# A change to a kernel

A Trainium2 kernel in Tile for eight cores. Each change is traced through the code before it is run; then its result is given, and at the end why.

## The inputs

From the reference program:

~~~python
kernel_name = 'mk_adj_preln_d1_adj_r2_5f6166'
_drawn_inputs = setup_float32
def setup_float32(seed: int=0):
    np.random.seed(seed)
    _w = jnp.asarray
    def _rec_inputs():
        import jax
        import jax.numpy as jnp
        _gk = jax.random.key(0)
        x = 7.22e-05 + 1 * jax.random.normal(jax.random.fold_in(_gk, 1), (64, 128, 1024), jnp.float32)
        _a = jax.random.bernoulli(jax.random.fold_in(_gk, 2), 0.03125, (128, 128))
        _a = jnp.logical_or(_a, jnp.swapaxes(_a, -1, -2))
        _a = jnp.logical_or(_a, jnp.eye(128, dtype=bool))
        _af = _a.astype(jnp.float32)
        _af = _af * jax.random.uniform(jax.random.fold_in(_gk, 3), (128, 128), jnp.float32, 0.05, 0.27663)
        adj = _af
        return (x, adj)
    x, adj = _rec_inputs()
    def _L0_gnn_setup():
        import jax, jax.numpy as jnp
        import numpy as np
        N, B, T = (1024, 16, 128)
        key = jax.random.key(0)
        k1, k2, k3, k4 = jax.random.split(key, 4)
        x = jax.random.normal(k1, (B, T, N), dtype=jnp.float32)
        weight = jax.random.normal(k2, (T, T), dtype=jnp.float32) * (1.0 / np.sqrt(T))
        bias = jax.random.normal(k3, (T,), dtype=jnp.float32) * 0.01
        u = jax.random.uniform(k4, (N * N, 2), dtype=jnp.float32, minval=1e-06, maxval=1.0 - 1e-06)
        gumbel = -jnp.log(-jnp.log(u))
        return {'x': x, 'weight': weight, 'bias': bias, 'gumbel': gumbel}
    _L0_gnn_all = _L0_gnn_setup()
    _L0_gnn_in = {k: v for k, v in _L0_gnn_all.items() if k in ('bias', 'gumbel')}
    del _L0_gnn_all
    return {'x': x, 'adj': adj, 'L0_gnn_bias': _L0_gnn_in['bias'], 'L0_gnn_gumbel': _L0_gnn_in['gumbel']}
def setup_float32(seed=0):
    import zlib
    import numpy as np
    out = dict(_drawn_inputs(seed))
    spreads = {}
    factors = {'L0_gnn_bias': 6.683, 'L0_gnn_gumbel': 5.902}
    for name, (base, spread) in spreads.items():
        noise = np.random.default_rng([zlib.crc32(name.encode()), seed]).standard_normal(out[name].shape)
        drawn = base * np.exp(spread * noise) if base else spread * noise
        out[name] = jnp.asarray(drawn.astype(out[name].dtype))
    for name, factor in factors.items():
        out[name] = (out[name] * factor).astype(out[name].dtype)
    return out
def setup_inputs():
    return {k: jnp.asarray(v).astype(jnp.bfloat16) for k, v in setup_float32(0).items()}
~~~

## The kernel

This version passes the check below.

~~~python
from concourse import mybir
import concourse.bass as bass
from concourse.libnrt import PhysicalAddress, logical_to_physical_core_id, get_dma_mask_from_physical
G = [list(range(8))]
BF = mybir.dt.bfloat16
F32 = mybir.dt.float32
U8 = mybir.dt.uint8
ALU = mybir.AluOpType
ACT = mybir.ActivationFunctionType
NB = 8
def input_shard_spec():
    return {"x": (("core_a", "core_b", "hbm"), None, None)}
def peers(arm):
    rank = arm.logical % 8
    base = arm.logical - rank
    out = []
    for r in range(8):
        pa = PhysicalAddress.from_phys(logical_to_physical_core_id(base + r))
        out.append((pa.pnc, pa.rid, get_dma_mask_from_physical(arm.pa.phys, pa.phys)))
    return rank, out
def kernel(tc, ins, outs):
    nc = tc.nc
    x, wt, bias, gum = ins["x"], ins["adj"], ins["L0_gnn_bias"], ins["L0_gnn_gumbel"]
    out = outs[0]
    Pool = mybir.EngineType.Pool
    SP = mybir.EngineType.SP
    V, S, T, P = nc.vector, nc.scalar, nc.tensor, nc.gpsimd
    with tc.sbuf_pool(name="sbuf", bufs=1) as pool, tc.psum_pool(name="ps", bufs=8) as pp:
        def bank():
            return pp.tile([128, 512], F32, name="bank")
        def tl(shape, dt, name):
            return pool.tile(shape, dt, name=name)
        xs = tl([128, NB, 1024], BF, "xs")
        u = tl([128, NB, 1024], BF, "u")
        xw = tl([128, 8, NB, 128], BF, "xw")
        recv = tl([128, 7, NB, 1024], BF, "recv")
        slot = lambda i, a, b: recv[:, i, a:b, :].rearrange("p a b -> p (a b)")
        gc = slot(0, 0, 2).rearrange("p (k q j c) -> p k q j c", k=8, q=4, c=2)
        gr = slot(0, 2, 4)
        gp = slot(0, 4, 6).rearrange("p (c k d) -> p c k d", c=2, k=8)
        junk, junk2 = slot(1, 0, 1), slot(1, 2, 3)
        dg = slot(1, 1, 2).rearrange("p (b t) -> p b t", b=NB)
        nm8 = [slot(5, c, c + 1).bitcast(U8).rearrange("p (r k d) -> p r k d", r=8, k=2) for c in range(4)]
        nmb = slot(6, 0, 8).rearrange("p (k n) -> p k n", k=8)
        a2a = tl([128, 8, 128], BF, "a2a")
        hs = tl([128, 8, 128], BF, "hs")
        xnt = tl([128, 128], BF, "xnt")
        xno = tl([128, 128], BF, "xno")
        xna = tl([128, 8, 128], BF, "xna")
        nmo = tl([128, 8, 128], BF, "nmo")
        nmo8 = tl([128, 8, 128], U8, "nmo8")
        adjo = tl([128, 8, 128], BF, "adjo")
        ngd = tl([128, 8, 128], F32, "ngd")
        ngs = tl([128, 8, 128], F32, "ngs")
        cm = ngd
        qt = ngd[:].rearrange("p k d -> p (k d)").rearrange("p (a b) -> p a b", a=2)
        wo = tl([128, 8, 128], BF, "wo")
        wsd = tl([128, 4, 8, 32], BF, "wsd")
        wa = [tl([128, 8, 8, 32], BF, f"wa{q}") for q in range(4)]
        drow = tl([128, 128], F32, "drow")
        q0row = tl([128, 8, 32], F32, "q0row")
        dcol1 = tl([128, 1], F32, "dcol1")
        dcol = tl([128, 8, 1], F32, "dcol")
        idb = tl([128, 128], BF, "idb")
        idn = tl([128, 128], BF, "idn")
        idf = tl([128, 128], F32, "idf")
        onesb = tl([128, 1], BF, "onesb")
        onesf = tl([128, 128], F32, "onesf")
        ebig = tl([128, 128], BF, "ebig")
        wsb = tl([128, 128], BF, "wsb")
        wb = tl([128, NB, 128], BF, "wb")
        bsb = tl([128, 1], F32, "bsb")
        bsbb = tl([128, 1], BF, "bsbb")
        st = tl([128, NB, 2, 6], F32, "st")
        mv = tl([128, NB, 2], F32, "mv")
        rstd = tl([128, NB], F32, "rstd")
        asum = tl([128, NB], F32, "asum")
        nmean = tl([128, NB], F32, "nmean")
        epst = tl([128, 1], F32, "epst")
        sq = tl([128, 128], F32, "sq")
        rn = tl([128, 1], F32, "rn")
        dtmp = tl([128, 128], F32, "dtmp")
        fl = lambda t, a, b: t[:, a:b, :].rearrange("p k d -> p (k d)")
        pid = nc.sync.partition_id()
        pidp = P.partition_id()
        xv = x.rearrange("b t n -> t b n")
        gcp = gum.rearrange("(q k j z m) c -> q j k z (m c)", q=4, k=8, j=32, z=4)
        gvr = gum.rearrange("(i j) c -> i (j c)", j=1024)
        with tc.manual_schedule(), tc.collective(replica_groups=G, shared_outs=[a2a[:], xna[:], dcol[:], q0row[:]] + nm8 + [w[:] for w in wa], sems=12) as cc:
            def bcast(dst, src, i, pat="R p f -> S p R f", **kw):
                return cc.remote_dma_broadcast_einops(dst, src, remote_sem=cc.sems[i], **(kw or dict(repeat=pat)))
            for b in range(NB):
                nc.sync.dma_start(out=xs[:, b, :], in_=xv[:, b, :])
                if b == 1:
                    nc.sync.dma_start(out=wsb[:], in_=wt[:, :])
            for q in range(4):
                nc.sync.dma_start(out=gr[32 * q:32 * q + 32, :], in_=gvr[bass.ds(pid * 32 + q * 256, 32), :])
            for q2 in range(4):
                for q in range(4):
                    nc.sync.dma_start(out=gc[32 * q2:32 * q2 + 32, :, q, :, :].rearrange("p k j c -> p k (j c)"), in_=gcp[q2][:, :, q, bass.ds(pid * 64, 64)])
            nc.sync.dma_start(out=bsbb[:], in_=bias.rearrange("(t o) -> t o", o=1))
            def diag(t, v, base):
                P.memset(t[:], base)
                P.affine_select(out=t[:], in_=t[:], compare_op=ALU.not_equal, fill=v, base=0, pattern=[[-1, 128]], channel_multiplier=1)
            diag(idb, 1.0, 0.0)
            diag(idn, -1.0, 0.0)
            diag(idf, 1.0, 0.0)
            diag(ebig, 1e30, 0.0)
            P.memset(onesb[:], 1.0)
            P.memset(onesf[:], 1.0)
            V.memset(epst[:], 1e-5)
            S.activation(out=rstd[:, 0:1], in_=epst[:], func=ACT.Sqrt)
            h0, h1 = bank(), bank()
            col = lambda t, b: t[:, b:b + 1]
            mean = {}
            def dve_sum(b):
                V.tensor_scalar(out=junk2, in0=xs[:, b, :], scalar1=1.0, scalar2=0.0, op0=ALU.mult, op1=ALU.add, accum_out=col(asum, b))
                V.tensor_scalar(out=col(nmean, b), in0=col(asum, b), scalar1=-1.0 / 1024, scalar2=None, op0=ALU.mult)
                mean[b] = (col(nmean, b), ALU.add)
            def act_sum(b):
                S.activation(out=junk, in_=xs[:, b, :], func=ACT.Identity, accum_out=col(asum, b))
                S.activation(out=col(nmean, b), in_=col(asum, b), func=ACT.Copy, scale=-1.0 / 1024)
                mean[b] = (col(nmean, b), ALU.add)
            def act_sq(b):
                S.activation(out=junk, in_=xs[:, b, :], func=ACT.Square, bias=col(nmean, b), accum_out=mv[:, b, 1:2])
                S.activation(out=col(rstd, b), in_=mv[:, b, 1:2], func=ACT.Sqrt, scale=1.0 / 1024, bias=epst[:])
            def bn(b):
                for h in range(2):
                    V.bn_stats(out=st[:, b, h, :], in_=xs[:, b, 512 * h:512 * h + 512])
                V.bn_aggr(out=mv[:, b, :], in_=st[:, b, :, :])
                mean[b] = (mv[:, b, 0:1], ALU.subtract)
            def act_std(b):
                S.activation(out=col(rstd, b), in_=mv[:, b, 1:2], func=ACT.Sqrt, bias=epst[:])
            def mku(b):
                m, op0 = mean[b]
                V.tensor_scalar(out=u[:, b, :].rearrange("p (r q j) -> p r q j", r=8, q=4), in0=xs[:, b, :].rearrange("p (q r j) -> p r q j", q=4, r=8),
                                scalar1=m, scalar2=0.0, op0=op0, op1=ALU.max)
            def rec(b):
                V.reciprocal(out=col(rstd, b), in_=col(rstd, b))
            def mkdg(b, e):
                e.tensor_scalar(out=dg[:, b, :], in0=idb[:], scalar1=col(rstd, b), scalar2=None, op0=ALU.mult)
            def mkwb(b, e):
                e.tensor_scalar(out=wb[:, b, :], in0=wsb[:], scalar1=col(rstd, b), scalar2=None, op0=ALU.mult)
            def hmm(b):
                for h, hp in ((0, h0), (1, h1)):
                    T.matmul(hp[:], lhsT=dg[:, b, :], rhs=u[:, b, 512 * h:512 * h + 512], start=b == 0, stop=b == NB - 1)
            xwps = {}
            def xwmm(b, h):
                ps = xwps[b, h] = bank()
                for i in range(4):
                    k = 4 * h + i
                    T.matmul(ps[:, 128 * i:128 * i + 128], lhsT=u[:, b, 128 * k:128 * k + 128], rhs=wb[:, b, :], start=i == 0, stop=i == 3)
            def xwev(b, h):
                S.copy(xw[:, 4 * h:4 * h + 4, b, :], xwps[b, h][:].rearrange("p (k o) -> p k o", k=4))
            dve_sum(0)
            act_sq(0)
            mku(0)
            bn(1)
            mku(1)
            act_sum(2)
            act_std(1)
            act_sq(2)
            rec(0)
            bn(3)
            mku(3)
            mku(2)
            rec(1)
            rec(2)
            act_sum(4)
            act_std(3)
            act_sq(4)
            mkdg(0, P)
            mkwb(0, P)
            mkdg(1, P)
            mkdg(2, P)
            mkwb(1, P)
            hmm(0)
            hmm(1)
            xwmm(0, 0)
            xwmm(0, 1)
            hmm(2)
            bn(5)
            mku(5)
            rec(3)
            mku(4)
            rec(4)
            mkdg(3, P)
            mkdg(4, P)
            hmm(3)
            hmm(4)
            xwmm(1, 0)
            xwmm(1, 1)
            act_sum(6)
            act_std(5)
            act_sq(6)
            bn(7)
            mku(7)
            rec(5)
            mkdg(5, V)
            mku(6)
            act_std(7)
            rec(6)
            mkdg(6, V)
            rec(7)
            mkdg(7, V)
            hmm(5)
            hmm(6)
            hmm(7)
            grv = gr.rearrange("p (q r j c) -> p c q r j", q=4, r=8, c=2)
            for c in range(2):
                for q in range(4):
                    P.tensor_copy(gp[:, c, :, 32 * q:32 * q + 32], grv[:, c, q, :, :])
            P.tensor_tensor(out=gp[:, 1, bass.ds(pidp, 1), :], in0=gp[:, 1, bass.ds(pidp, 1), :], in1=ebig[:].unsqueeze(1), op=ALU.subtract)
            V.tensor_copy(fl(hs, 0, 4), h0[:])
            S.copy(fl(hs, 4, 8), h1[:])
            inc = bcast(a2a[:], hs[:], 0, rearrange="R p S f -> S p R f")
            cc.wait_inc(cc.sems[0], inc, acquire=[a2a[:]])
            for b in range(2, 8):
                mkwb(b, V)
            V.tensor_tensor(out=ngd[:].rearrange("p k (q j) -> p k q j", q=4), in0=gc[:, :, :, :, 1], in1=gc[:, :, :, :, 0], op=ALU.subtract)
            gps = [bank(), bank()]
            for k in range(8):
                o = gps[k // 4][:, 128 * (k % 4):128 * (k % 4) + 128]
                T.matmul(o, lhsT=gp[:, 1, k, :], rhs=idb[:], start=k % 4 == 0, stop=False, skip_group_check=True)
                T.matmul(o, lhsT=gp[:, 0, k, :], rhs=idn[:], start=False, stop=k % 4 == 3, skip_group_check=True)
            for h in range(2):
                V.tensor_tensor(out=fl(ngs, 4 * h, 4 * h + 4), in0=gps[h][:], in1=fl(ngd, 4 * h, 4 * h + 4), op=ALU.min)
            for b in (0, 1):
                xwev(b, 0)
                xwev(b, 1)
            sp = bank()
            for r in range(8):
                T.matmul(sp[:, 0:128], lhsT=a2a[:, r, :], rhs=idb[:], start=r == 0, stop=r == 7)
            S.activation(out=sq[:], in_=sp[:, 0:128], func=ACT.Square, accum_out=rn[:])
            S.activation(out=rn[:], in_=rn[:], func=ACT.Sqrt)
            V.tensor_scalar(out=rn[:], in0=rn[:], scalar1=6.4e-11, scalar2=None, op0=ALU.max)
            V.reciprocal(out=rn[:], in_=rn[:])
            V.tensor_scalar(out=xnt[:], in0=sp[:, 0:128], scalar1=rn[:], scalar2=None, op0=ALU.mult)
            xwmm(2, 0)
            npz = bank()
            T.matmul(npz[:, 0:128], lhsT=xnt[:], rhs=idb[:], start=True, stop=True)
            V.tensor_copy(xno[:], npz[:, 0:128])
            inc = bcast(xna[:], xno[:], 1)
            cc.wait_inc(cc.sems[1], inc, acquire=[xna[:]])
            xwev(2, 0)
            for b, h in ((2, 1), (3, 0), (3, 1)):
                xwmm(b, h)
                xwev(b, h)
            sims = [bank(), bank()]
            for k in range(8):
                T.matmul(sims[k // 4][:, 128 * (k % 4):128 * (k % 4) + 128], lhsT=xna[:, k, :], rhs=xno[:], start=k % 4 == 0, stop=k % 4 == 3)
            for c in range(4):
                V.tensor_tensor(out=fl(nmo8, 2 * c, 2 * c + 2), in0=sims[c // 2][:, 256 * (c % 2):256 * (c % 2) + 256], in1=fl(ngs, 2 * c, 2 * c + 2), op=ALU.is_gt)
                inc = bcast(nm8[c].rearrange("p r k d -> p r (k d)"), fl(nmo8, 2 * c, 2 * c + 2), 2 + c)
                S.copy(fl(nmo, 2 * c, 2 * c + 2), fl(nmo8, 2 * c, 2 * c + 2))
            for c in range(4):
                cc.wait_inc(cc.sems[2 + c], inc, acquire=[nm8[c]])
            def mkadj(h):
                V.tensor_tensor(out=fl(adjo, 4 * h, 4 * h + 4), in0=sims[h][:], in1=fl(ngd, 4 * h, 4 * h + 4), op=ALU.is_gt)
            def cast(k, e, a=0, b=8):
                o = nmb[:, k, 128 * a:128 * b].rearrange("p (r d) -> p r d", d=128)
                i = nm8[k // 2][:, a:b, k % 2, :]
                (S.copy if e is S else e.tensor_copy)(o, i)
            mkadj(0)
            for b, h in ((4, 0), (4, 1)):
                xwmm(b, h)
                xwev(b, h)
            for b, h in ((5, 0), (5, 1), (6, 0), (6, 1), (7, 0), (7, 1)):
                xwmm(b, h)
            cast(0, V)
            cast(1, S)
            cast(2, V)
            cast(3, P)
            xwev(5, 0)
            xwev(5, 1)
            cast(4, V)
            cast(5, S)
            cast(6, V)
            cast(7, S, 0, 4)
            cast(7, P, 4, 8)
            mkadj(1)
            for b, h in ((6, 0), (6, 1), (7, 0), (7, 1)):
                xwev(b, h)
            cps = [bank(), bank()]
            for k in range(8):
                for m in range(8):
                    T.matmul(cps[m // 4][:, 128 * (m % 4):128 * (m % 4) + 128], lhsT=nmb[:, k, 128 * m:128 * m + 128], rhs=nmo[:, k, :],
                             start=k == 0 and m % 4 == 0, stop=k == 7 and m % 4 == 3, skip_group_check=True)
            def wquart(a, b):
                for h in range(2):
                    V.tensor_tensor(out=cm[:, 4 * h:4 * h + 4, a:b], in0=cps[h][:].rearrange("p (m d) -> p m d", m=4)[:, :, a:b], in1=adjo[:, 4 * h:4 * h + 4, a:b], op=ALU.mult)
            def wsend(q):
                return bcast(wa[q][:].rearrange("p r k j -> p r (k j)"), wsd[:, q, :, :].rearrange("p k j -> p (k j)"), 7 + q)
            wquart(0, 32)
            S.activation(out=wsd[:, 0, :, :], in_=cm[:, :, 0:32], func=ACT.Square)
            incq = wsend(0)
            wquart(32, 128)
            S.activation(out=wo[:], in_=cm[:], func=ACT.Square)
            dpc = bank()
            for k in range(8):
                T.matmul(dpc[:, 0:1], lhsT=wo[:, k, :], rhs=onesb[:, 0:1], start=k == 0, stop=k == 7)
            S.activation(out=dcol1[:], in_=dpc[:, 0:1], func=ACT.Sqrt)
            V.tensor_scalar(out=dcol1[:], in0=dcol1[:], scalar1=1.0, scalar2=None, op0=ALU.max)
            V.reciprocal(out=dcol1[:], in_=dcol1[:])
            V.scalar_tensor_tensor(out=dcol1[:], in0=dpc[:, 0:1], scalar=1.5, in1=dcol1[:], op0=ALU.is_gt, op1=ALU.mult)
            inc = bcast(dcol[:], dcol1[:], 6)
            cc.wait_inc(cc.sems[6], inc, acquire=[dcol[:]])
            V.tensor_scalar(out=dtmp[:], in0=idf[:], scalar1=dcol1[:], scalar2=None, op0=ALU.mult)
            dp = bank()
            T.matmul(dp[:, 0:128], lhsT=onesf[:], rhs=dtmp[:], start=True, stop=True)
            S.copy(drow[:], dp[:, 0:128])
            inc = bcast(q0row[:], drow[:, 0:32], 11)
            cc.wait_inc(cc.sems[11], inc, acquire=[q0row[:]])
            cc.wait_inc(cc.sems[7], incq, acquire=[wa[0][:]])
            def wscale(q, ks, e):
                for k in ks:
                    if e is S:
                        S.activation(out=wa[q][:, :, k, :], in_=wa[q][:, :, k, :], func=ACT.Copy, scale=dcol[:, k, :])
                    else:
                        V.tensor_scalar(out=wa[q][:, :, k, :], in0=wa[q][:, :, k, :], scalar1=dcol[:, k, :], scalar2=None, op0=ALU.mult)
            wscale(0, (0, 1, 3, 4, 6), V)
            wscale(0, (2, 5, 7), S)
            for q in range(1, 4):
                db = drow[:, 32 * q:32 * q + 32].unsqueeze(1).broadcast_to([128, 8, 32])
                V.tensor_tensor(out=wsd[:, q, :, :], in0=wo[:, :, 32 * q:32 * q + 32], in1=db, op=ALU.mult)
                wsend(q)
            for q in range(1, 4):
                cc.wait_inc(cc.sems[7 + q], incq, acquire=[wa[q][:]])
            V.tensor_copy(bsb[:], bsbb[:])
            res = u[:].rearrange("p b n -> p (b n)").rearrange("p (q b n) -> p q b n", q=4, b=NB)
            q0b = q0row[:].rearrange("p r j -> p (r j)").unsqueeze(1).broadcast_to([128, 2, 256])
            for q in range(4):
                for bp in range(4):
                    ps = bank()
                    for i in range(2):
                        for k in range(8):
                            T.matmul(ps[:, 256 * i:256 * i + 256], lhsT=xw[:, k, 2 * bp + i, :], rhs=wa[q][:, :, k, :], start=i == 0 and k == 0, stop=i == 1 and k == 7, skip_group_check=True)
                    xo = xs[:, 2 * bp:2 * bp + 2, 256 * q:256 * q + 256]
                    pin = ps[:].rearrange("p (b n) -> p b n", b=2)
                    if q == 0:
                        tt = qt[:, bp % 2, :].rearrange("p (b n) -> p b n", b=2)
                        V.tensor_tensor(out=tt, in0=pin, in1=q0b, op=ALU.mult)
                        pin = tt
                    V.scalar_tensor_tensor(out=res[:, q, 2 * bp:2 * bp + 2, :], in0=pin, scalar=bsb[:, 0:1], in1=xo, op0=ALU.add, op1=ALU.add)
                    if bp == 1 and q < 3:
                        wscale(q + 1, (0, 1, 3, 4, 6), V)
                        wscale(q + 1, (2, 5, 7), S)
        pieces = [(0, 0, 2), (0, 2, 4), (0, 4, 6), (0, 6, 8)] + [(q, h, h + 4) for q in range(1, 4) for h in (0, 4)]
        NP = len(pieces)
        rv = recv[:].rearrange("p r b n -> p r (b n)").rearrange("p r (q b n) -> p r q b n", q=4, b=NB)
        def view(t, q, a, b):
            return t[:, q, a:b, :]
        with tc.collective(replica_groups=G, shared_outs=[recv[:]], sems=7 * NP) as cc:
            for arm in tc.SwitchCoreId([Pool], n=128):
                rank, ps = peers(arm)
                p = ps[0]
                if rank != 0:
                    for i, pc in enumerate(pieces):
                        cc.remote_dma(view(rv[:, rank - 1], *pc), view(res, *pc), remote_sem=cc.sems[(rank - 1) * NP + i], pid=p[0], routing_id=p[1], dma_engine_mask=p[2])
                else:
                    cc.wait_entry_barrier(synchronizes=[recv[:]])
                    for i, pc in enumerate(pieces):
                        for r in range(1, 8):
                            cc.wait_inc(cc.sems[(r - 1) * NP + i], 16 if r < 4 else 8, acquire=[view(rv[:, r - 1], *pc)])
        o = out.rearrange("(r b) t n -> t r b n", r=8)
        pid2 = nc.sync.partition_id()
        for arm in tc.Switch({SP: pid2}, 8):
            if arm == 0:
                for i, (q, a, b) in enumerate(pieces):
                    for r in (0, 1, 4, 5, 2, 3, 6, 7):
                        src = res if r == 0 else rv[:, r - 1]
                        nc.sync.dma_start(out=o[:, r, a:b, 256 * q:256 * q + 256], in_=view(src, q, a, b))
~~~

## The check

Each version is built for the chip and then run in the instruction-level simulator with its race detector on. The run must end, and the outputs must be finite and agree with the reference within bounds. A version can fail by a data race, a semaphore race, a deadlock, NaN or inf, wrong values, a read of memory that it has not written, or a refusal by the build. The simulator fills memory that was never written with NaN and refuses most reads of bytes that still belong to an earlier tile. Tile gives a tile its slot at its first write; tiles of one tag take their slots in the order in which the code first writes them, while other ready work may be reordered; a deadlock over slots is found when the kernel is built.

## Change 1, to the kernel above

~~~diff
--- before.py
+++ after.py
@@ -25,7 +25,7 @@
     Pool = mybir.EngineType.Pool
     SP = mybir.EngineType.SP
     V, S, T, P = nc.vector, nc.scalar, nc.tensor, nc.gpsimd
-    with tc.sbuf_pool(name="sbuf", bufs=1) as pool, tc.psum_pool(name="ps", bufs=8) as pp:
+    with tc.sbuf_pool(name="sbuf", bufs=1) as pool, tc.psum_pool(name="ps", bufs=7) as pp:
         def bank():
             return pp.tile([128, 512], F32, name="bank")
         def tl(shape, dt, name):
@@ -35,13 +35,14 @@
         xw = tl([128, 8, NB, 128], BF, "xw")
         recv = tl([128, 7, NB, 1024], BF, "recv")
         slot = lambda i, a, b: recv[:, i, a:b, :].rearrange("p a b -> p (a b)")
-        gc = slot(0, 0, 2).rearrange("p (k q j c) -> p k q j c", k=8, q=4, c=2)
-        gr = slot(0, 2, 4)
-        gp = slot(0, 4, 6).rearrange("p (c k d) -> p c k d", c=2, k=8)
-        junk, junk2 = slot(1, 0, 1), slot(1, 2, 3)
-        dg = slot(1, 1, 2).rearrange("p (b t) -> p b t", b=NB)
-        nm8 = [slot(5, c, c + 1).bitcast(U8).rearrange("p (r k d) -> p r k d", r=8, k=2) for c in range(4)]
-        nmb = slot(6, 0, 8).rearrange("p (k n) -> p k n", k=8)
+        gc = slot(0, 2, 4).rearrange("p (k q j c) -> p k q j c", k=8, q=4, c=2)
+        gr = slot(0, 4, 6)
+        gp = slot(0, 6, 8).rearrange("p (c k d) -> p c k d", c=2, k=8)
+        junk, junk2 = slot(1, 2, 3), slot(1, 4, 5)
+        dg = slot(1, 3, 4).rearrange("p (b t) -> p b t", b=NB)
+        nm8 = [slot(5, 2 + c, 3 + c).bitcast(U8).rearrange("p (r k d) -> p r k d", r=8, k=2) for c in range(4)]
+        nmb = [slot(6, 2 + k, 3 + k) for k in range(6)] + [slot(4, 2 + k, 3 + k) for k in range(2)]
+        rv = recv[:].rearrange("p r b n -> p r (b n)").rearrange("p r (q b n) -> p r q b n", q=4, b=NB)
         a2a = tl([128, 8, 128], BF, "a2a")
         hs = tl([128, 8, 128], BF, "hs")
         xnt = tl([128, 128], BF, "xnt")
@@ -79,6 +80,7 @@
         epst = tl([128, 1], F32, "epst")
         sq = tl([128, 128], F32, "sq")
         rn = tl([128, 1], F32, "rn")
+        dmask = tl([128, 1], F32, "dmask")
         dtmp = tl([128, 128], F32, "dtmp")
         fl = lambda t, a, b: t[:, a:b, :].rearrange("p k d -> p (k d)")
         pid = nc.sync.partition_id()
@@ -86,7 +88,54 @@
         xv = x.rearrange("b t n -> t b n")
         gcp = gum.rearrange("(q k j z m) c -> q j k z (m c)", q=4, k=8, j=32, z=4)
         gvr = gum.rearrange("(i j) c -> i (j c)", j=1024)
-        with tc.manual_schedule(), tc.collective(replica_groups=G, shared_outs=[a2a[:], xna[:], dcol[:], q0row[:]] + nm8 + [w[:] for w in wa], sems=12) as cc:
+        pa = [(0, 0, 1), (0, 1, 2), (0, 2, 4), (0, 4, 6), (0, 6, 8)]
+        pb = [(q, h, h + 4) for q in range(1, 4) for h in (0, 4)]
+        res = u[:].rearrange("p b n -> p (b n)").rearrange("p (q b n) -> p q b n", q=4, b=NB)
+        q0b = q0row[:].rearrange("p r j -> p (r j)").unsqueeze(1)
+        ov = out.rearrange("(r b) t n -> t r b n", r=8)
+        def view(t, q, a, b):
+            return t[:, q, a:b, :]
+        def exchange(cc, base, pieces, barrier):
+            n = len(pieces)
+            for arm in tc.SwitchCoreId([Pool], n=128):
+                rank, ps = peers(arm)
+                p = ps[0]
+                if rank != 0:
+                    for i, pc in enumerate(pieces):
+                        cc.remote_dma(view(rv[:, rank - 1], *pc), view(res, *pc), remote_sem=cc.sems[base + (rank - 1) * n + i], pid=p[0], routing_id=p[1], dma_engine_mask=p[2])
+                else:
+                    if barrier:
+                        cc.wait_entry_barrier(synchronizes=[rv[:, :, 1:4]])
+                    for i, pc in enumerate(pieces):
+                        for r in range(1, 8):
+                            cc.wait_inc(cc.sems[base + (r - 1) * n + i], 16 if r < 4 else 8, acquire=[view(rv[:, r - 1], *pc)])
+        def write(pieces, regs, engs):
+            for arm in tc.Switch(regs, 8):
+                if arm == 0:
+                    for q, a, b in pieces:
+                        for r in (0, 1, 4, 5, 2, 3, 6, 7):
+                            src = res if r == 0 else rv[:, r - 1]
+                            e = engs[r % len(engs)]
+                            e.dma_start(out=ov[:, r, a:b, 256 * q:256 * q + 256], in_=view(src, q, a, b))
+        def evac(q, a, n, ps):
+            pin = ps[:, 0:256 * n].rearrange("p (b n) -> p b n", b=n)
+            xo = xs[:, a:a + n, 256 * q:256 * q + 256]
+            if q == 0:
+                tt = qt[:, (a // 2) % 2, 256 * (a % 2):256 * (a % 2) + 256 * n].rearrange("p (b n) -> p b n", b=n)
+                V.tensor_tensor(out=tt, in0=pin, in1=q0b.broadcast_to([128, n, 256]), op=ALU.mult)
+                pin = tt
+            V.scalar_tensor_tensor(out=res[:, q, a:a + n, :], in0=pin, scalar=bsb[:, 0:1], in1=xo, op0=ALU.add, op1=ALU.add)
+        def main(q, a, n):
+            ps = bank()
+            for i in range(n):
+                for k in range(8):
+                    T.matmul(ps[:, 256 * i:256 * i + 256], lhsT=xw[:, k, a + i, :], rhs=wa[q][:, :, k, :], start=i == 0 and k == 0, stop=i == n - 1 and k == 7, skip_group_check=True)
+            evac(q, a, n, ps)
+        wps = pp.tile([128, 512], F32, name="warm", bufs=1)
+        def warm(n):
+            for i in range(n):
+                T.matmul(wps[:], lhsT=idb[:], rhs=xs[:, 0, 0:512], start=True, stop=True)
+        with tc.manual_schedule(), tc.collective(replica_groups=G, shared_outs=[a2a[:], xna[:], dcol[:], q0row[:], rv[:, :, 0]] + nm8 + [w[:] for w in wa], sems=12 + 35) as cc:
             def bcast(dst, src, i, pat="R p f -> S p R f", **kw):
                 return cc.remote_dma_broadcast_einops(dst, src, remote_sem=cc.sems[i], **(kw or dict(repeat=pat)))
             for b in range(NB):
@@ -175,10 +224,12 @@
             mkdg(2, P)
             mkwb(1, P)
             hmm(0)
-            hmm(1)
+            warm(2)
             xwmm(0, 0)
             xwmm(0, 1)
+            hmm(1)
             hmm(2)
+            warm(3)
             bn(5)
             mku(5)
             rec(3)
@@ -187,16 +238,16 @@
             mkdg(3, P)
             mkdg(4, P)
             hmm(3)
+            warm(1)
             hmm(4)
             xwmm(1, 0)
-            xwmm(1, 1)
+            warm(3)
             act_sum(6)
             act_std(5)
             act_sq(6)
             bn(7)
             mku(7)
             rec(5)
-            mkdg(5, V)
             mku(6)
             act_std(7)
             rec(6)
@@ -210,6 +261,8 @@
             for c in range(2):
                 for q in range(4):
                     P.tensor_copy(gp[:, c, :, 32 * q:32 * q + 32], grv[:, c, q, :, :])
+                if c == 0:
+                    mkdg(5, P)
             P.tensor_tensor(out=gp[:, 1, bass.ds(pidp, 1), :], in0=gp[:, 1, bass.ds(pidp, 1), :], in1=ebig[:].unsqueeze(1), op=ALU.subtract)
             V.tensor_copy(fl(hs, 0, 4), h0[:])
             S.copy(fl(hs, 4, 8), h1[:])
@@ -223,11 +276,13 @@
                 o = gps[k // 4][:, 128 * (k % 4):128 * (k % 4) + 128]
                 T.matmul(o, lhsT=gp[:, 1, k, :], rhs=idb[:], start=k % 4 == 0, stop=False, skip_group_check=True)
                 T.matmul(o, lhsT=gp[:, 0, k, :], rhs=idn[:], start=False, stop=k % 4 == 3, skip_group_check=True)
-            for h in range(2):
-                V.tensor_tensor(out=fl(ngs, 4 * h, 4 * h + 4), in0=gps[h][:], in1=fl(ngd, 4 * h, 4 * h + 4), op=ALU.min)
-            for b in (0, 1):
-                xwev(b, 0)
-                xwev(b, 1)
+            xwev(0, 0)
+            xwev(0, 1)
+            xwev(1, 0)
+            xwmm(1, 1)
+            xwmm(2, 0)
+            xwev(1, 1)
+            warm(3)
             sp = bank()
             for r in range(8):
                 T.matmul(sp[:, 0:128], lhsT=a2a[:, r, :], rhs=idb[:], start=r == 0, stop=r == 7)
@@ -236,16 +291,19 @@
             V.tensor_scalar(out=rn[:], in0=rn[:], scalar1=6.4e-11, scalar2=None, op0=ALU.max)
             V.reciprocal(out=rn[:], in_=rn[:])
             V.tensor_scalar(out=xnt[:], in0=sp[:, 0:128], scalar1=rn[:], scalar2=None, op0=ALU.mult)
-            xwmm(2, 0)
+            warm(3)
             npz = bank()
             T.matmul(npz[:, 0:128], lhsT=xnt[:], rhs=idb[:], start=True, stop=True)
             V.tensor_copy(xno[:], npz[:, 0:128])
             inc = bcast(xna[:], xno[:], 1)
             cc.wait_inc(cc.sems[1], inc, acquire=[xna[:]])
+            for h in range(2):
+                V.tensor_tensor(out=fl(ngs, 4 * h, 4 * h + 4), in0=gps[h][:], in1=fl(ngd, 4 * h, 4 * h + 4), op=ALU.min)
             xwev(2, 0)
             for b, h in ((2, 1), (3, 0), (3, 1)):
                 xwmm(b, h)
                 xwev(b, h)
+            warm(4)
             sims = [bank(), bank()]
             for k in range(8):
                 T.matmul(sims[k // 4][:, 128 * (k % 4):128 * (k % 4) + 128], lhsT=xna[:, k, :], rhs=xno[:], start=k % 4 == 0, stop=k % 4 == 3)
@@ -258,33 +316,32 @@
             def mkadj(h):
                 V.tensor_tensor(out=fl(adjo, 4 * h, 4 * h + 4), in0=sims[h][:], in1=fl(ngd, 4 * h, 4 * h + 4), op=ALU.is_gt)
             def cast(k, e, a=0, b=8):
-                o = nmb[:, k, 128 * a:128 * b].rearrange("p (r d) -> p r d", d=128)
+                o = nmb[k][:, 128 * a:128 * b].rearrange("p (r d) -> p r d", d=128)
                 i = nm8[k // 2][:, a:b, k % 2, :]
                 (S.copy if e is S else e.tensor_copy)(o, i)
             mkadj(0)
             for b, h in ((4, 0), (4, 1)):
                 xwmm(b, h)
                 xwev(b, h)
-            for b, h in ((5, 0), (5, 1), (6, 0), (6, 1), (7, 0), (7, 1)):
+            for b, h in ((5, 0), (5, 1), (6, 0), (6, 1)):
                 xwmm(b, h)
+            warm(2)
             cast(0, V)
             cast(1, S)
             cast(2, V)
             cast(3, P)
-            xwev(5, 0)
-            xwev(5, 1)
             cast(4, V)
             cast(5, S)
             cast(6, V)
+            cast(7, P, 4, 8)
             cast(7, S, 0, 4)
-            cast(7, P, 4, 8)
             mkadj(1)
-            for b, h in ((6, 0), (6, 1), (7, 0), (7, 1)):
+            for b, h in ((5, 0), (5, 1), (6, 0), (6, 1)):
                 xwev(b, h)
             cps = [bank(), bank()]
             for k in range(8):
                 for m in range(8):
-                    T.matmul(cps[m // 4][:, 128 * (m % 4):128 * (m % 4) + 128], lhsT=nmb[:, k, 128 * m:128 * m + 128], rhs=nmo[:, k, :],
+                    T.matmul(cps[m // 4][:, 128 * (m % 4):128 * (m % 4) + 128], lhsT=nmb[k][:, 128 * m:128 * m + 128], rhs=nmo[:, k, :],
                              start=k == 0 and m % 4 == 0, stop=k == 7 and m % 4 == 3, skip_group_check=True)
             def wquart(a, b):
                 for h in range(2):
@@ -295,78 +352,61 @@
             S.activation(out=wsd[:, 0, :, :], in_=cm[:, :, 0:32], func=ACT.Square)
             incq = wsend(0)
             wquart(32, 128)
-            S.activation(out=wo[:], in_=cm[:], func=ACT.Square)
+            for h in range(2):
+                S.activation(out=wo[:, 4 * h:4 * h + 4, 32:128], in_=cm[:, 4 * h:4 * h + 4, 32:128], func=ACT.Square)
+            P.tensor_copy(wo[:, :, 0:32], wsd[:, 0, :, :])
+            xwmm(7, 0)
+            xwmm(7, 1)
+            warm(4)
             dpc = bank()
             for k in range(8):
                 T.matmul(dpc[:, 0:1], lhsT=wo[:, k, :], rhs=onesb[:, 0:1], start=k == 0, stop=k == 7)
-            S.activation(out=dcol1[:], in_=dpc[:, 0:1], func=ACT.Sqrt)
-            V.tensor_scalar(out=dcol1[:], in0=dcol1[:], scalar1=1.0, scalar2=None, op0=ALU.max)
+            V.tensor_scalar(out=dcol1[:], in0=dpc[:, 0:1], scalar1=1.0, scalar2=None, op0=ALU.max)
             V.reciprocal(out=dcol1[:], in_=dcol1[:])
-            V.scalar_tensor_tensor(out=dcol1[:], in0=dpc[:, 0:1], scalar=1.5, in1=dcol1[:], op0=ALU.is_gt, op1=ALU.mult)
+            V.tensor_scalar(out=dmask[:], in0=dpc[:, 0:1], scalar1=1.5, scalar2=None, op0=ALU.is_gt)
+            S.activation(out=dcol1[:], in_=dcol1[:], func=ACT.Sqrt, scale=dmask[:])
             inc = bcast(dcol[:], dcol1[:], 6)
             cc.wait_inc(cc.sems[6], inc, acquire=[dcol[:]])
             V.tensor_scalar(out=dtmp[:], in0=idf[:], scalar1=dcol1[:], scalar2=None, op0=ALU.mult)
+            xwev(7, 0)
+            xwev(7, 1)
+            warm(3)
             dp = bank()
             T.matmul(dp[:, 0:128], lhsT=onesf[:], rhs=dtmp[:], start=True, stop=True)
             S.copy(drow[:], dp[:, 0:128])
             inc = bcast(q0row[:], drow[:, 0:32], 11)
             cc.wait_inc(cc.sems[11], inc, acquire=[q0row[:]])
             cc.wait_inc(cc.sems[7], incq, acquire=[wa[0][:]])
+            warm(4)
             def wscale(q, ks, e):
                 for k in ks:
                     if e is S:
                         S.activation(out=wa[q][:, :, k, :], in_=wa[q][:, :, k, :], func=ACT.Copy, scale=dcol[:, k, :])
                     else:
                         V.tensor_scalar(out=wa[q][:, :, k, :], in0=wa[q][:, :, k, :], scalar1=dcol[:, k, :], scalar2=None, op0=ALU.mult)
-            wscale(0, (0, 1, 3, 4, 6), V)
-            wscale(0, (2, 5, 7), S)
-            for q in range(1, 4):
+            def wsc(q):
                 db = drow[:, 32 * q:32 * q + 32].unsqueeze(1).broadcast_to([128, 8, 32])
                 V.tensor_tensor(out=wsd[:, q, :, :], in0=wo[:, :, 32 * q:32 * q + 32], in1=db, op=ALU.mult)
                 wsend(q)
+            wscale(0, (0, 1, 2, 4, 5, 6), V)
+            wscale(0, (3, 7), S)
+            wsc(1)
+            V.tensor_copy(bsb[:], bsbb[:])
+            main(0, 0, 1)
+            main(0, 1, 1)
+            main(0, 2, 2)
+            main(0, 4, 2)
+            main(0, 6, 2)
+            exchange(cc, 12, pa, False)
+            write(pa, {SP: nc.sync.partition_id(), mybir.EngineType.Activation: nc.scalar.partition_id()}, (nc.sync, nc.scalar))
+            wsc(2)
+            wsc(3)
             for q in range(1, 4):
                 cc.wait_inc(cc.sems[7 + q], incq, acquire=[wa[q][:]])
-            V.tensor_copy(bsb[:], bsbb[:])
-            res = u[:].rearrange("p b n -> p (b n)").rearrange("p (q b n) -> p q b n", q=4, b=NB)
-            q0b = q0row[:].rearrange("p r j -> p (r j)").unsqueeze(1).broadcast_to([128, 2, 256])
-            for q in range(4):
-                for bp in range(4):
-                    ps = bank()
-                    for i in range(2):
-                        for k in range(8):
-                            T.matmul(ps[:, 256 * i:256 * i + 256], lhsT=xw[:, k, 2 * bp + i, :], rhs=wa[q][:, :, k, :], start=i == 0 and k == 0, stop=i == 1 and k == 7, skip_group_check=True)
-                    xo = xs[:, 2 * bp:2 * bp + 2, 256 * q:256 * q + 256]
-                    pin = ps[:].rearrange("p (b n) -> p b n", b=2)
-                    if q == 0:
-                        tt = qt[:, bp % 2, :].rearrange("p (b n) -> p b n", b=2)
-                        V.tensor_tensor(out=tt, in0=pin, in1=q0b, op=ALU.mult)
-                        pin = tt
-                    V.scalar_tensor_tensor(out=res[:, q, 2 * bp:2 * bp + 2, :], in0=pin, scalar=bsb[:, 0:1], in1=xo, op0=ALU.add, op1=ALU.add)
-                    if bp == 1 and q < 3:
-                        wscale(q + 1, (0, 1, 3, 4, 6), V)
-                        wscale(q + 1, (2, 5, 7), S)
-        pieces = [(0, 0, 2), (0, 2, 4), (0, 4, 6), (0, 6, 8)] + [(q, h, h + 4) for q in range(1, 4) for h in (0, 4)]
-        NP = len(pieces)
-        rv = recv[:].rearrange("p r b n -> p r (b n)").rearrange("p r (q b n) -> p r q b n", q=4, b=NB)
-        def view(t, q, a, b):
-            return t[:, q, a:b, :]
-        with tc.collective(replica_groups=G, shared_outs=[recv[:]], sems=7 * NP) as cc:
-            for arm in tc.SwitchCoreId([Pool], n=128):
-                rank, ps = peers(arm)
-                p = ps[0]
-                if rank != 0:
-                    for i, pc in enumerate(pieces):
-                        cc.remote_dma(view(rv[:, rank - 1], *pc), view(res, *pc), remote_sem=cc.sems[(rank - 1) * NP + i], pid=p[0], routing_id=p[1], dma_engine_mask=p[2])
-                else:
-                    cc.wait_entry_barrier(synchronizes=[recv[:]])
-                    for i, pc in enumerate(pieces):
-                        for r in range(1, 8):
-                            cc.wait_inc(cc.sems[(r - 1) * NP + i], 16 if r < 4 else 8, acquire=[view(rv[:, r - 1], *pc)])
-        o = out.rearrange("(r b) t n -> t r b n", r=8)
-        pid2 = nc.sync.partition_id()
-        for arm in tc.Switch({SP: pid2}, 8):
-            if arm == 0:
-                for i, (q, a, b) in enumerate(pieces):
-                    for r in (0, 1, 4, 5, 2, 3, 6, 7):
-                        src = res if r == 0 else rv[:, r - 1]
-                        nc.sync.dma_start(out=o[:, r, a:b, 256 * q:256 * q + 256], in_=view(src, q, a, b))
+            for q in range(1, 4):
+                wscale(q, range(8), V)
+                for a in range(0, 8, 2):
+                    main(q, a, 2)
+        with tc.collective(replica_groups=G, shared_outs=[rv[:, :, 1:4]], sems=7 * len(pb)) as cc:
+            exchange(cc, 0, pb, True)
+        write(pb, {SP: nc.sync.partition_id()}, (nc.sync,))
~~~

### Trace

1. The diff in order.
 - PSUM pool: `bufs=8` becomes `bufs=7`. A new tag `warm` with `bufs=1` holds `wps`.
 - Scratch views inside `recv` shift by two slots; `nmb` becomes a list; `rv` is defined early.
 - New tile `dmask`, [128, 1] F32.
 - Helpers `exchange`, `write`, `evac`, `main` and `warm` are added. The first collective gains `rv[:, :, 0]` and 12 + 35 semaphores.
 - Phase one: `hmm(1)` moves behind `xwmm(0, 1)`, `xwmm(1, 1)` leaves, and `mkdg(5, V)` is removed.
 - Gumbel loop: `if c == 0: mkdg(5, P)` is added.
 - After `gps`: `xwev`, `xwmm(1, 1)` and `xwmm(2, 0)` are reordered, and `ngs` moves behind the `xna` wait.
 - Casts, `xwmm(7, *)`, `wo`, and the `dcol1` chain with `dmask` change.
 - The tail splits into pieces `pa` (q = 0) inside the first collective and `pb` (q = 1 to 3) in a second one.

2. PSUM slots: can seven run dry? First writes under `bank` run h0, h1, (0,0), (0,1), (1,0), gps0, gps1, which is seven. The eighth is (1,1). It can take h0's slot, since `V.tensor_copy(fl(hs, 0, 4), h0[:])` is written earlier. (2,0) takes h1's, released by `S.copy(fl(hs, 4, 8), h1[:])`. sp and npz follow `xwev(0, 0)` and `xwev(0, 1)`. A middle stretch holds two sims and (5,0), (5,1), (6,0), (6,1), six in all. Even in strict rotation (6,1) needs sims0, whose last reader `mkadj(0)` is already written. Later cps takes two, (7,0) and (7,1) two, dpc one, and dp one, so at most six. With `wps` the banks total 8, and a [128, 512] F32 tile is 2 KiB, one bank. No cycle over slots appears.

3. Is `warm` legal? It reads `idb` and `xs[:, 0, 0:512]`, both bf16 in SBUF, into 512 fp32 columns with `start=True`. Its first call follows `hmm(0)`, by which time batch 0 has been loaded and `idb` built. No engine reads `wps`, and only TensorE touches it, so there is no PSUM collision on that bank.

4. Do the scratch views avoid the early landing area? `rv[:, :, 0]` is the first 2048 elements of each r, that is slots b = 0 and 1. The views now occupy: recv 0 slots 2 to 7 (`gc`, `gr`, `gp`); recv 1 slots 2, 3 and 4 (`junk`, `dg`, `junk2`); recv 5 slots 2 to 5 (`nm8`); recv 6 slots 2 to 7 and recv 4 slots 2 and 3 (`nmb`). None is below 2 and none overlaps another. A peer's q = 0 result therefore cannot land on live scratch.

5. `dg` deserves its own question, because its maker moved: who writes `dg[:, 5, :]` before `hmm(5)` reads it? `mkdg` writes `dg[:, b, :]`, 128 columns at 128·b inside recv 1 slot 3. Taken in the code's order: b = 0 by `mkdg(0, P)` ahead of `hmm(0)`; b = 1 and 2 likewise ahead of `hmm(1)` and `hmm(2)`; b = 3 and 4 by `mkdg(3, P)` and `mkdg(4, P)` ahead of `hmm(3)` and `hmm(4)`. Next come `rec(5)`, `mku(6)`, `act_std(7)`, `rec(6)`, `mkdg(6, V)`, `rec(7)`, `mkdg(7, V)`, and then `hmm(5)`, `hmm(6)`, `hmm(7)`. The line `mkdg(5, V)` that stood after `rec(5)` is gone.

6. Could the three `hmm` calls have moved behind the new `mkdg(5, P)`? The hunk headers settle it. `@@ -187,16 +238,16 @@` ends 51 lines further on in the new file than in the old, and `@@ -210,6 +261,8 @@` starts with the same offset of 51. The lines between are unchanged and include `hmm(5)`, `hmm(6)`, `hmm(7)` and `grv = ...`. The new call sits inside `for c in range(2)`, after the c = 0 copies, hence after `hmm(5)` in program order.

7. Could scheduling mend this? Dependencies are traced from accesses in the order written. `hmm(5)` reads columns 640 to 767 of recv 1 slot 3, then `mkdg(5, P)` writes them. That is a write after a read, so the Pool write is held until the matmul has read. No edge makes the matmul wait for the Pool, and reordering respects the recorded edge.

8. Do those bytes hold anything earlier? `junk` fills slot 2 and `junk2` slot 4 of recv 1, each exactly 1024 elements. The `mkdg` calls for other b cover other 128-column ranges of slot 3. `gc`, `gr`, `gp`, `nm8` and `nmb` are in recv 0, 4, 5 and 6, and q = 0 remote pieces land in slots 0 and 1. The bytes at b = 5 are never written before the read. The simulator has them as NaN, and `hmm(5)` uses them as `lhsT` in both halves, on every core and every schedule. The NaN would then pass into h0, h1, `hs` and `a2a`.

9. Remaining places. `xwmm(1, 1)` uses `wb` 1 from `mkwb(1, P)`, and `xwmm(2, 0)` uses `wb` 2 from the loop above it. `wo[:, :, 0:32]` is copied from `wsd[:, 0]` on Pool, SBUF to SBUF, and the later `wsc` calls write only `wsd` q = 1 to 3.

10. The `dcol1` chain: `max(d, 1)`, reciprocal, then Sqrt with scale `dmask` of 0 or 1 gives 1/sqrt(d) or 0, the same as before. `dmask` is written by VectorE before ScalarE reads it, and a [128, 1] operand is allowed as an ACTIVATE scale by the Trainium skill's page "ScalarE: Activation LUTs".

11. The tail: `main(0, 0, 1)` and `main(0, 1, 1)` use `qt` row 0, columns 0 to 255 and 256 to 511; `main(0, 2, 2)` uses row 1. Batch pieces in `pa` match the five calls. Semaphores are 12 + (r-1)·5 + i, last 12 + 34 = 46 of 47. The second collective has 42 for 7 × 6. `exchange(cc, 12, pa, False)` skips its own entry barrier; the first collective's internal handling of that is not printed and is not guessed at.

12. Weighing. The read in steps 5 to 8 happens on every schedule, in the first phase, ahead of any exchange or tail question. Its cause is a matmul reading memory that nothing has written, and NaN further on would be only its consequence. The forecast is a read of never-written memory at `hmm(5)`.

Verdict before the run: it reads memory that it has not written, or goes out of bounds (chance of passing: 4 in 100).

### Result

The version read memory that it had not written, or went out of bounds.

~~~text
concourse.bass_interp.WorkerFailure: Worker process crashed during simulation: 1 (exit code 1), 2 (exit code 1), 3 (exit code 1), 4 (exit code 1), 5 (exit code 1), 6 (exit code 1), 7 (exit code 1), 8 (exit code 1)
Worker 1 raised RuntimeError: Attempt to read data for sbuf tensor recv_103 (id: 9) accessed memory that's uninitialized
(The other workers' errors are in this exception's `raised`, and on stderr.)
~~~

## Trying a fix

Steps 5 to 8 already found this fault: worker 1's message names `recv_103`, the tile behind `dg`, and `hmm(5)` reads `dg[:, 5, :]` before `mkdg(5, P)`. The three matmul calls must follow that write; moving them keeps the change's Pool placement.

~~~diff
--- before.py
+++ after.py
@@ -255,7 +255,4 @@
             rec(7)
             mkdg(7, V)
-            hmm(5)
-            hmm(6)
-            hmm(7)
             grv = gr.rearrange("p (q r j c) -> p c q r j", q=4, r=8, c=2)
             for c in range(2):
@@ -265,4 +262,7 @@
                     mkdg(5, P)
             P.tensor_tensor(out=gp[:, 1, bass.ds(pidp, 1), :], in0=gp[:, 1, bass.ds(pidp, 1), :], in1=ebig[:].unsqueeze(1), op=ALU.subtract)
+            hmm(5)
+            hmm(6)
+            hmm(7)
             V.tensor_copy(fl(hs, 0, 4), h0[:])
             S.copy(fl(hs, 4, 8), h1[:])
~~~

`mkdg(5, P)` now precedes `hmm(5)`, so the matmul waits for the Pool write, and `hmm(7)` still closes both groups before `hs` is copied. TensorE's order and the seven `bank` slots stay as they were, and no Pool instruction in the loop waits for these matmuls. What remains is a fault that the early stop hid, most likely in the split exchange with its skipped entry barrier; that weighs less than the closed fault. Chance of passing: 79 in 100.

The patched version passed the check.

The run confirms the reordered calls and the split exchange in the simulator; the patched version was not run on a chip. The patch cures the fault: `hmm(5)` now waits for the Pool's write of its diagonal, and for no Pool instruction written after it. Only `hmm(5)` had to follow that write, not all three calls; moving `hmm(6)` and `hmm(7)` with it keeps `hmm(7)`, which carries the `stop`, last in both groups. It gives up the overlap of `hmm(5)`, and of `hmm(6)` and `hmm(7)` queued behind it, with the c = 0 copies. `mkdg(5, P)` placed after `rec(5)` and ahead of `hmm(5)` would mend it as well (not run).

## Why change 1 failed

Dependencies follow the written order: a read written ahead of the write that should feed it gets no wait for that write, and the write only waits behind the read. The message names only the tile `recv_103`; that the read is the one in `hmm(5)` follows from the code's order, and the patch, which moves only the three `hmm` calls, bears it out. Before the change, `mkdg(5, V)` stood ahead of `hmm(5)` and protected it. A chip would be harmed too: by the code, the matmul would multiply `u` by stale SBUF bytes instead of the scaled diagonal (not run).

The trace in hindsight. Steps 5 to 8 decided it: the removed writer, the hunk offsets of 51 that keep `hmm(5)` ahead of the new call, and the other writers of `recv`. Step 8 is loose in "The NaN would then pass into h0, h1": the run refused the read itself, so no NaN travelled. Step 1 can be misread on one count: the first collective had 12 semaphores already and gains 35. Step 9's `wb` order and step 10's `dmask` chain hold. The patched version keeps the PSUM, scratch, `dcol1` and tail code, which settles those doubts for the simulator, including the skipped entry barrier that step 11 left to unprinted code.

To carry over. When a change moves the call that fills a scratch slice to a later place or another engine, find the first reader of that slice in written order, using hunk offsets for unprinted lines, and check that this reader is still written after the call that fills the slice.
